# A change to a kernel

A Trainium2 kernel in raw Bass. Each change is traced through the code before it is run; then its result is given, and at the end why.

## The inputs

From the reference program:

~~~python
kernel_name = 'mk_flamingo_gated_d1_seqx_r4_2a2c68'
~~~

The reference program's inputs, by name, type and shape:

~~~text
x: float32 [4, 1024, 256]
ctx_1024: float32 [4, 77, 256]
g_xattn: float32 [1]
g_ffn: float32 [1]
L0_xattn_W_q: float32 [256, 256]
L0_xattn_b_q: float32 [256]
L0_xattn_W_k: float32 [256, 256]
L0_xattn_b_k: float32 [256]
L0_xattn_W_v: float32 [256, 256]
L0_xattn_b_v: float32 [256]
L0_xattn_W_o: float32 [256, 256]
L0_xattn_b_o: float32 [256]
L0_ffn_ln_g: float32 [256]
L0_ffn_ln_b: float32 [256]
L0_ffn_Wr: float32 [256, 7]
L0_ffn_W1: float32 [7, 256, 1024]
L0_ffn_W3: float32 [7, 256, 1024]
L0_ffn_W2: float32 [7, 1024, 256]
L0_ffn_W1s: float32 [256, 1024]
L0_ffn_W3s: float32 [256, 1024]
L0_ffn_W2s: float32 [1024, 256]
~~~

## The kernel

This version passes the check below. Parts that the changes do not touch are left out, as marked.

~~~python
from contextlib import ExitStack
import concourse.bass as bass
import concourse.mybir as mybir
F32 = mybir.dt.float32
F32R = mybir.dt.float32r
I32 = mybir.dt.int32
U32 = mybir.dt.uint32
ALU = mybir.AluOpType
ACT = mybir.ActivationFunctionType
AX = mybir.AxisListType
P = 128
B, S, D = 4, 1024, 256
SK = 77
H, DH = 16, 16
FF = 1024
E = 7
# ... lines 17 to 19 left out
N = 512
TT = N // P
NB = T // N
KD = D // P
NF = FF // P
NPAIR = H // 2
NG = H // 4
RT = 122
NR = CAP // RT
HALF = CAP // 2
NTT = T // P
NSL = E * NR
WCOLS = KD * FF
# ... lines 33 to 41 stand in the diff
TABLE_AT = 4
NSTEP0 = WCOLS // PIECE
MAX_HEADS = ((0, 6), (6, 12), (12, 16))
class Turn:
# ... lines 46 to 48 left out
    def at(self, n):
        return isinstance(self.n, int) and self.n == n
    def next(self):
# ... lines 52 to 69 stand in the diff
    nxt("transpose_x")
    do("attention_hi", b)
    up(1)
# ... lines 73 to 78 stand in the diff
    nxt("maxima", 0)
    up(3)
# ... lines 81 to 89 left out
    nxt("maxima", 2)
    down(4)
    down(5)
# ... lines 93 to 107 stand in the diff
        do("up", e, n)
    def down(n, e=f):
        do("down", e, n)
# ... lines 111 to 151 left out
    do("shared_out", b)
def token_blocks(eng, steps):
    def do(step, *args):
# ... lines 155 to 168 stand in the diff
    period(do, Turn(NB // 2 - 2, 1))
    period(do, Turn(NB // 2 - 1, 0))
    last_period(do, end)
# ... lines 172 to 185 left out
        self.eng, self.sem, self.base, self.k = eng, sem, base, 0
# ... lines 187 to 191 left out
def build(nc, a, out):
# ... lines 193 to 198 left out
    AR = sb("split_operands", [P, 142 * KB], F32R)
# ... lines 200 to 208 left out
    W0 = ar(0, 2, 3, WCOLS)
    W1_ = ar(48, 2, 3, WCOLS)
# ... lines 211 to 217 stand in the diff
    hTs = [ar(130, 2, KD, N), ar(106, 2, KD, N)]
    gT = ar(114, 2, RING, N)
    ctx_s = ar(114, 2, KD, B * SK)
    k_s = ar(119, 2, KD, B * SK)
    xe = [ar(130, 2, KD, CAP), ar(96, 2, KD, CAP)]
    wrs = sb("router_split", [P, KD, 2 * E], F32R)
    mtr = sb("row_max_T", [H, N], F32R)
# ... lines 225 to 234 left out
    xb = [af(0, TT, D), af(4, TT, D)]
    prob = [af(8, 2, N), af(12, 2, N)]
    vst = af(16, 2, 2, 4, P)
    vall = af(24, B, D)
    x1 = [af(28, TT, D), af(32, TT, D)]
    zb = af(36, TT, D)
    att = zb.rearrange("p a b -> p (a b)").rearrange("p (k n) -> p k n", k=KD)
# ... lines 242 to 249 left out
    watt_stage = af(8, 4, 2 * D)
    sh_stage = [af(32, WCOLS // 2), af(40, WCOLS // 2), gf.rearrange("p a n -> p (a n)")]
    ctx_f = af(36, KD, B, SK)
    ident = sb("ident", [P, P])
# ... lines 254 to 256 left out
    lgs = sb("logits_T", [2 * E, N])
    tbo = sb("gated_bias_o", [P, D])
    bvb = sb("bias_v", [SK, D])
    bq = sb("bias_q", [P, KD])
    bk = sb("bias_k", [P, KD])
    lng = sb("ln_gain", [P, KD])
    lnb = sb("ln_bias", [P, KD])
    wrf = sb("router_raw", [P, KD, E])
    gx = sb("gate_x", [P, 1])
    gy = sb("gate_f", [P, 1])
    tgx = sb("tanh_gate_x", [P, 1])
    tgf = sb("tanh_gate_f", [P, 1])
    passed = sb("all_set", [P, 1])
# ... lines 270 to 274 left out
    mx = sb("row_max", [P, TT, H])
# ... lines 276 to 281 left out
    bank = [ctx.enter_context(nc.psum_tensor(f"bank{j}", [P, 512], F32)) for j in range(8)]
    kscr = nc.dram_tensor("k_scratch", (2, D, B * SK), F32).ap()
    zscr = nc.dram_tensor("z_scratch", (T, D), F32).ap()
    at = {}
# ... lines 286 to 290 left out
        at[region_kb] = off + n
# ... lines 292 to 303 left out
    r_steps = rt(24, NR)
# ... lines 305 to 311 stand in the diff
    scores_ready exp_done pv_done recip_done attn_done ah_ready al_ready oproj_ready x1_ready mv2_ready rstd2_pre rstd2_ready
    z_ready z_stored zT_ready hh_ready hf_ready hl_ready lg_ready lgs_ready lgT_ready lg_done
# ... lines 314 to 317 left out
    sig = {n: sem(n) for n in names}
    stage_loaded = [sig["stage_loaded0"], sig["stage_loaded1"]]
    shared_loaded = [sig[f"shared_loaded{j}"] for j in range(3)]
    x_loaded = [sig["x_loaded0"], sig["x_loaded1"]]
    out_stored = [sig["out_stored0"], sig["out_stored1"]]
    x_rows = a["x"].rearrange("b s d -> (b s) d").rearrange("(n t p) d -> n p t d", t=TT, p=P)
# ... lines 324 to 332 left out
           a["L0_ffn_W2s"].rearrange("(k p) d -> p k d", p=P)]
# ... lines 334 to 372 stand in the diff
            m, part = h // 2, h % 2
            kk = wsv[m].shape[1] // 2
            sp.dma_start(sh_stage[h % 3].rearrange("p (k f) -> p k f", k=kk), wsv[m][:, part * kk:(part + 1) * kk])\
# ... lines 376 to 384 stand in the diff
                sp.wait_ge(sig["zeros_ready"], 1)
# ... lines 386 to 392 stand in the diff
                    for w in range(2):
                        sp.dma_start(kst[base + 16 * w:base + 16 * w + 16, :, w, :].bitcast(F32), ks[part, w, :, :, bt, :])\
# ... lines 395 to 406 stand in the diff
                sp.dma_start(qst[96:112, r0:r1, :].bitcast(F32),
                             mtr[:, :].bitcast(F32).unsqueeze(1).broadcast_to([H, r1 - r0, N])).then_inc(loaded, 16)
        def store_z(b):
            sp.wait_ge(sig["z_ready"], (b.n + 1) * TT)
            sp.dma_start(z_rows[b.n], zb).then_inc(sig["z_stored"], 16)
            if not (b.at(NB - 2) or b.at(NB - 1)):
                sp.dma_start(xb[b.c], x_rows[b.n + 2]).then_inc(x_loaded[b.c], 16)
        def store_out(b):
# ... lines 415 to 418 left out
        def load_weights(e):
            for j in range(3):
                sp.wait_ge(sig["wsplit_lo"], (e.n * 3 + 3 + j) * NSTEP0)
                buf, _ = matrix(e, j)
                sp.dma_start(stage[buf].rearrange("p (k f) -> p k f", k=wv[j].shape[2]), wv[j][e.n])\
                  .then_inc(stage_loaded[buf], 16)
        def expert(e):
            if not e.at(E - 1):
                load_weights(e.next())
        def first_weights(b):
# ... lines 429 to 436 stand in the diff
        sp.wait_ge(sig["scattered"], 16 * NR * E)
    @block.gpsimd
    def _(pool):
        st = Steps(pool, sig["pool_const"], 0)
        def do(ins):
            st.did(ins)
            st.wait()
        pool.sem_inc(sig["ye_free"], 1)
        do(pool.memset(ident[:, :], 0.0))
# ... lines 446 to 456 stand in the diff
                              pattern=[[1, P]], channel_multiplier=-1))
        do(pool.memset(vst[0:SK], 0.0))
# ... lines 459 to 466 stand in the diff
            apart(pool)
            pool.tensor_scalar(vs[0][:, :], mv[0][:, :, 1], EPS, None, ALU.add).then_inc(sig["rstd_pre"], 1)
# ... lines 469 to 471 left out
            pool.wait_ge(sig["tbo_ready"], 1)
            for t in range(TT):
                pool.tensor_tensor(xb[b.c][:, t], xb[b.c][:, t], tbo[:, :], ALU.add).then_inc(sig["xb_ready"], 1)
# ... lines 475 to 484 stand in the diff
                        src = vall[0:SK, b.i, :].rearrange("t (g w j d) -> t g w j d", g=2, w=2, j=4)[:, :, par, j, :]
                        pool.tensor_copy(vst[0:SK, :, par, j, val_at(par, j):val_at(par, j) + DH], src)\
                            .then_inc(sig["vst_ready"], 1)
                        pool.wait_ge(sig["vst_ready"], b.i * 8 + par * 4 + j + 1)
        def norm2(b):
# ... lines 490 to 527 left out
        def gather(n):
            pool.wait_ge(sig["gather_idx"], n)
            apart(pool)
            for t in range(NR):
                pool.indirect_dma_start(xg[0:RT, t, :], None, zscr,
                                        bass.IndirectOffsetOnAxis(ap=gidx[0:RT, t:t + 1].bitcast(U32), axis=0))\
# ... lines 534 to 540 stand in the diff
        def expert(e):
            if not e.at(E - 1):
                pool.wait_ge(sig["xeT_ready"], (e.n + 1) * 2 * KD)
                gather(e.n + 2)
            for half in range(2):
                pool.wait_ge(sig["acc_done"], T // P + (e.n * 2 + half + 1) * (NR // 2))
                apart(pool)
                for t in range(half * NR // 2, (half + 1) * NR // 2):
                    pool.indirect_dma_start(out2, bass.IndirectOffsetOnAxis(ap=sidx[e.c][0:RT, t:t + 1].bitcast(U32), axis=0),
                                            ye[0:RT, t, :], None, bounds_check=T - 1, oob_is_err=False,
                                            compute_op=ALU.add).then_inc(sig["scattered"], 16)
            pool.wait_ge(sig["scattered"], (e.n + 1) * NR * 16)
            pool.sem_inc(sig["ye_free"], 1)
# ... lines 554 to 580 stand in the diff
                act.copy(xT[:, 0, k], bank[6 + k][:, :]).then_inc(sig["xh_ready"], 1)
# ... lines 582 to 592 stand in the diff
                act.wait_ge(sig["pv_done"], b.n * NPAIR + p - 1)
            for w in range(2):
                last = act.activation(prob[p % 2][0:SK, w], bank[2 * (p % 2) + w][0:SK, :], ACT.Exp, scale=DH ** -0.5)
            last.then_inc(sig["exp_done"], 1)
        def first_scores(b):
            for p in range(2):
                exps(b, p)
# ... lines 600 to 610 stand in the diff
                act.activation(hTs[b.c][:, 0, k], bank[3 + k][:, :], ACT.Identity, bias=lnb[:, k:k + 1],
                               scale=lng[:, k:k + 1]).then_inc(sig["hh_ready"], 1)
        def logits(b):
            act.wait_ge(sig["lg_ready"], b.n + 1)
            act.copy(lgs[:, :], bank[5][0:2 * E, :]).then_inc(sig["lgs_ready"], 1)
# ... lines 616 to 618 left out
        def up(b, f):
# ... lines 620 to 649 left out
        def place(k):
            if k == 1:
                first_pieces(3)
        def store_last(b):
            if b.at(NB - 1):
                act.wait_ge(sig["acc_done"], NB * TT)
                act.dma_start(out_rows[b.n], x1[b.c]).then_inc(out_stored[b.c], 16)
# ... lines 657 to 666 stand in the diff
            for n in range(2 * NF + 1):
                if n < 2 * NF:
                    act.wait_ge(sig["a_ready"], base + n + 1)
                    if n >= 2:
                        act.wait_ge(sig["gmul_done"], base + n - 1)
                    act.activation(sil[n % 2][:, 0:HALF], bank[2 * (n % 2)][:, 0:HALF], ACT.Silu)\
                       .then_inc(sig["sil_done"], 1)
                if n >= 1:
                    act.wait_ge(sig["gmul_done"], base + n)
                    act.copy(gT[:, 0, (n - 1) % RING, 0:HALF], gf[:, (n - 1) % 2, 0:HALF]).then_inc(sig["gh_ready"], 1)
                if not e.at(E - 1) and n < NPIECE:
                    split_piece(e.next(), n)
                if not e.at(E - 1) and n in XT_AT:
                    xe_hi(e.next(), XT_AT.index(n))
# ... lines 681 to 714 stand in the diff
            st.wait()
            apart(dve)
            for t in range(TT):
                last = dve.bn_aggr(mv[which][:, t], stt[which][:, t])
# ... lines 719 to 721 left out
        def norm(b):
# ... lines 723 to 733 left out
        def transpose_x(b):
            for k in range(KD):
                dve.wait_ge(sig["xh_ready"], b.n * KD + k + 1)
                dve.tensor_tensor(xT[:, 1, k], bank[6 + k][:, :], xT[:, 0, k].bitcast(F32), ALU.subtract)\
                   .then_inc(sig["xl_ready"], 1)
# ... lines 739 to 746 stand in the diff
            for j, (h0, h1) in enumerate(MAX_HEADS):
                last = dve.tensor_reduce(mx[:, t, h0:h1],
                                         bank[3 + j][:, 0:(h1 - h0) * SK].rearrange("p (h t) -> p h t", t=SK), AX.X, ALU.max)
            last.then_inc(sig["m_done"], 1)
        def scores(b):
            dve.wait_ge(sig["z_stored"], b.n * 16)
            for g in range(NG):
                dve.wait_ge(sig["pv_done"], b.n * NPAIR + 2 * g + 2)
                dve.wait_ge(sig["hl_ready"], b.n * KD)
                dve.wait_ge(sig["attn_done"], b.n * NG + g)
                va, dn = (slice(0, 64), slice(64, 128)) if g % 2 == 0 else (slice(64, 128), slice(0, 64))
                dve.reciprocal(rc[va, :], bank[4 + g % 2][dn, :]).then_inc(sig["recip_done"], 1)
# ... lines 759 to 764 stand in the diff
            dve.wait_ge(out_stored[b.c], b.i * 16 + 16 * b.c)
            for t in range(TT):
                dve.wait_ge(sig["oproj_ready"], b.n * TT + t + 1)
                dve.scalar_tensor_tensor(out=x1[b.c][:, t], in0=bank[3 + t % 3][:, 0:D], scalar=tgx[:, 0:1],
                                         in1=xb[b.c][:, t], op0=ALU.mult, op1=ALU.add).then_inc(sig["x1_ready"], 1)
            dve.wait_ge(sig["x1_ready"], (b.n + 1) * TT)
# ... lines 771 to 773 left out
        def norm2(b):
# ... lines 775 to 815 left out
        def do(ins):
            rst.did(ins)
            rst.wait()
# ... lines 819 to 892 left out
        def xe_lo(e, g):
            k, half = g % KD, g // KD
            cols = slice(half * HALF, (half + 1) * HALF)
# ... lines 896 to 901 left out
            dve.tensor_tensor(xe[e.c][:, 1, k, cols], hf[:, 0:HALF], xe[e.c][:, 0, k, cols].bitcast(F32), ALU.subtract)\
               .then_inc(sig["xe_lo"], 1)
# ... lines 904 to 913 stand in the diff
            dve.tensor_copy(gw[e.c][0:RT, :], tabw[0:RT, bass.ds(e.n * NR, NR)]).then_inc(sig["gw_ready"], 1)
        def split_piece(e, n):
            m, j = n // 4, n % 4
            buf, _ = matrix(e, m)
            dve.wait_ge(sig["wsplit_hi"], e.n * NPIECE + 4 * NSTEP0 + n + 1)
            w = W1_ if e.c == 0 else W0
            cols = slice(j * PIECE, (j + 1) * PIECE)
# ... lines 921 to 959 left out
    def _(pe):
        def three(o, lhs, rhs, first, last):
# ... lines 962 to 985 stand in the diff
                        pe.wait_ge(sig["xn_ready"], b.n * TT + t + 1)
                    mm = pe.transpose(bank[6 + k][:, t * P:(t + 1) * P], xn[:, t, k * P:(k + 1) * P], ident[:, :])
# ... lines 988 to 994 stand in the diff
                    mm = three(bank[4 + m][:, :], [wat[:, j, 0, k, m * P:(m + 1) * P] for j in range(2)],
                               [xT[:, j, k] for j in range(2)], k == 0, k == KD - 1)
# ... lines 997 to 1024 stand in the diff
            pe.wait_ge(sig["exp_done"], b.n * NPAIR + p + 1)
            for w in range(2):
                h = 2 * p + w
                g, j = h // 4, h % 4
                mm = pe.matmul(bank[4 + g % 2][:, :], vst[0:SK, g // 2, g % 2, j, :], prob[p % 2][0:SK, w],
                               start=(j == 0), stop=(j == 3))
# ... lines 1031 to 1047 stand in the diff
                pe.wait_ge(sig["exp_done"], b.n * NPAIR + p - 1)
                pair_scores(b, p)
                pv(b, p - 1)
# ... lines 1051 to 1061 stand in the diff
            if not b.at(NB - 1):
                pe.wait_ge(sig["m_done"], (b.n + 1) * TT + 1)
            for k in range(KD):
                for t in range(TT):
                    if k == 0:
                        pe.wait_ge(sig["z_ready"], b.n * TT + t + 1)
                    mm = pe.transpose(bank[3 + k][:, t * P:(t + 1) * P], zb[:, t, k * P:(k + 1) * P], ident[:, :])
                mm.then_inc(sig["zT_ready"], 1)
        def logits(b):
# ... lines 1071 to 1073 left out
            for k in range(KD):
                for j in range(2):
                    mm = pe.matmul(bank[5][0:2 * E, :], wrs[:, k, :], hTs[b.c][:, j, k], start=(k + j == 0),
                                   stop=(k + j == 2))
            mm.then_inc(sig["lg_ready"], 1)
        def logits_T(b):
            pe.wait_ge(sig["lgs_ready"], b.n + 1)
            apart(pe)
            for t in range(TT):
                mm = pe.transpose(bank[3][:, 16 * t:16 * t + 2 * E], lgs[:, t * P:(t + 1) * P], ident[0:2 * E, 0:2 * E])
            mm.then_inc(sig["lgT_ready"], 1)
        def up(b, f):
            if b.at(0) and f == 0:
                pe.wait_ge(sig["wsplit_lo"], 4 * NSTEP0)
            for w, ready in ((0, sig["a_ready"]), (1, sig["b_ready"])):
# ... lines 1089 to 1092 left out
                for k in range(KD):
                    mm = three(bank[(2 * f + w) % 3][:, :],
# ... lines 1095 to 1097 left out
        def down(b, f):
            pe.wait_ge(sig["gl_ready"], b.n * NF + f + 1)
            for t in range(TT):
                o = bank[6 + t // 2][:, t % 2 * D:t % 2 * D + D]
                lhs = [gT[:, j, f % RING, t * P:(t + 1) * P] for j in range(2)]
                rhs = [W0[:, j, 2, f * D:(f + 1) * D] for j in range(2)]
                pe.matmul(o, lhs[0], rhs[0], start=(f == 0 and t % 2 == 0), stop=False, skip_group_check=True)
                pe.matmul(o, lhs[0], rhs[1], start=False, stop=False, skip_group_check=True)
                mm = pe.matmul(o, lhs[1], rhs[0], start=False, stop=(f == NF - 1), skip_group_check=True)
                if f == NF - 1:
                    mm.then_inc(sig["acc_ready"], 1)
# ... lines 1109 to 1121 left out
        def xpose(e, g):
# ... lines 1123 to 1127 left out
            for t in range(NR // 2):
                mm = pe.transpose(ps[:, t * RT:(t + 1) * RT], xg[0:RT, half * (NR // 2) + t, k * P:(k + 1) * P],
                                  ident[0:RT, 0:RT])
            mm.then_inc(sig["xeT_ready"], 1)
# ... lines 1132 to 1138 stand in the diff
        def expert(e):
            base = NB * NF + e.n * 2 * NF
            w = W1_ if e.c == 0 else W0
            def down(n):
                half, f = n // NF, n % NF
                pe.wait_ge(sig["gl_ready"], base + n + 1)
                if f == 0:
                    pe.wait_ge(sig["acc_done"], T // P + (e.n * 2 + half) * (NR // 2))
                for t in range(NR // 2):
                    mm = three(bank[4 + t][0:RT, 0:D], [gT[:, j, n % RING, t * RT:(t + 1) * RT] for j in range(2)],
                               [w[:, j, 2, f * D:(f + 1) * D] for j in range(2)], f == 0, f == NF - 1)
                    if f == NF - 1:
                        mm.then_inc(sig["acc_ready"], 1)
# ... lines 1152 to 1184 left out
    for name, src in [*INS.items(), *((n, n) for n in SAME)]:
# ... lines 1186 to 1195 left out
~~~

## The check

Each version is built for the chip and then run in the instruction-level simulator with its race detector on. The run must end, and the outputs must be finite and agree with the reference within bounds. A version can fail by a data race, a semaphore race, a deadlock, NaN or inf, wrong values, a read of memory that it has not written, or a refusal by the build. The simulator fills memory that was never written with NaN and refuses most reads of bytes that still belong to an earlier tile.

## Change 1, to the kernel above

~~~diff
--- before.py
+++ after.py
@@ -33,9 +33,10 @@
 PIECE = 512
 NPIECE = 3 * WCOLS // PIECE
 RING = 4
-NCONST = 11
+NCONST = 9
 NQST = 13
 XE_BANK = (3, 4, 5, 1)
+MT_BANK = (3, 6)
 XT_AT = (6, 8, 10, 12)
 OHB = 4
 OHV = 8
@@ -52,18 +53,46 @@
         return Turn(self.i, 1) if self.c == 0 else Turn(self.i + 1, 0)
     def prev(self):
         return Turn(self.i, 0) if self.c == 1 else Turn(self.i - 1, 1)
-def period(do, b, first=False):
+def first_period(do, b):
+    n = b.next()
+    do("project_keys")
+    do("norm", b)
+    do("keys_lo")
+    do("transpose_x", b)
+    do("queries", b)
+    do("norm", n)
+    do("project_values")
+    do("keys", b)
+    do("stack", b)
+    do("transpose_x", n)
+    do("queries", n)
+    for t in range(TT):
+        do("maxima", b, t)
+    do("maxima_T", b)
+    do("stack_maxima", b)
+    for t in range(TT):
+        do("maxima", n, t)
+    do("first_scores", b)
+    do("maxima_T", n)
+    do("scores", b)
+    do("stack", n)
+    do("stack_maxima", n)
+    do("first_scores", n)
+    do("attention_hi", b)
+    do("project", b)
+    do("norm2", b)
+    do("transpose_z", b)
+    do("norm", n.next())
+    do("logits", b)
+    do("logits_T", b)
+def period(do, b):
     n, f = b.next(), b.prev()
     def nxt(step, *args):
         do(step, n, *args)
     def up(k):
-        if first:
-            do("split_shared", k)
-        else:
-            do("up", f, k)
+        do("up", f, k)
     def down(k):
-        if not first:
-            do("down", f, k)
+        do("down", f, k)
     nxt("keys")
     do("scores", b)
     up(0)
@@ -73,6 +102,7 @@
     up(2)
     do("project", b)
     nxt("queries")
+    nxt("stack")
     do("norm2", b)
     down(0)
     down(1)
@@ -93,15 +123,14 @@
     nxt("maxima", 3)
     up(7)
     nxt("maxima_T")
-    if not first:
-        down(6)
-        do("last_hidden", f)
+    nxt("stack_maxima")
+    down(6)
+    do("last_hidden", f)
     nxt("first_scores")
     if not b.at(NB - 2):
         do("norm", n.next())
-    if not first:
-        down(7)
-        do("shared_out", f)
+    down(7)
+    do("shared_out", f)
 def last_period(do, b):
     f = b.prev()
     def up(n, e=f):
@@ -155,14 +184,7 @@
         if step in steps:
             steps[step](*args)
     start, end = Turn(0, 0), Turn(NB // 2 - 1, 1)
-    for step in ("keys", "norm", "transpose_x", "queries"):
-        do(step, start)
-    do("norm", start.next())
-    for t in range(TT):
-        do("maxima", start, t)
-    do("maxima_T", start)
-    do("first_scores", start)
-    period(do, start, first=True)
+    first_period(do, start)
     with eng.Fori(0, NB // 2 - 2) as i:
         period(do, Turn(i, 1))
         period(do, Turn(i + 1, 0))
@@ -211,7 +233,6 @@
     wat = ar(48, 2, 4, KD, D)
     xT = ar(64, 2, KD, N)
     qT = ar(72, 2, KD, N)
-    aT = qT
     qst = ar(80, NPAIR, N)
     kst = ar(96, NPAIR, 2, SK)
     kbd = ar(101, KD, 8, SK)
@@ -305,7 +326,7 @@
     r_row = rc[:, 0:OHB * RT].rearrange("p (a b) -> p a b", a=OHB)
     r_val = [rt(36, OHV, 2, NSL), rt(44, OHV, 2, NSL)]
     assert at[16] <= 8 * KB and at[24] <= 4 * KB and at[36] <= 4 * KB
-    names = """passed consts_loaded stage_loaded0 stage_loaded1 shared_loaded0 shared_loaded1 shared_loaded2 x_loaded0 x_loaded1 ident_ready zeros_ready pool_const
+    names = """passed consts_loaded ctx_loaded wk_loaded wq_loaded stage_loaded0 stage_loaded1 shared_loaded0 shared_loaded1 shared_loaded2 x_loaded0 x_loaded1 ident_ready zeros_ready ones_ready pool_const
     tanh_done wsplit_hi wsplit_lo tbo_ready ctx_hi ctx_lo wr_hi wr_ready kps_ready k_hi k_lo k_stored vps_ready v_ready
     mv_ready rstd_pre rstd_ready xn_ready xb_ready xT_ready xh_ready xl_ready q_ready qh_ready ql_ready
     qst_loaded qst_rest_loaded kst_loaded kbd_loaded vst_ready m_ready m_done mT_ready mtr_ready
@@ -334,39 +355,31 @@
     def matrix(e, m):
         buf = (e.c + m) % 2
         order = [(0, 0), (0, 2), (1, 1)] if buf == 0 else [(0, 1), (1, 0), (1, 2)]
-        before = 64 if buf == 0 else 0
+        before = 32 if buf == 0 else 0
         return buf, (e.i * 3 + order.index((e.c, m)) + 1) * 16 + before
+    def q_of(b):
+        return hTs[0] if b.at(0) else qT
     def apart(eng):
         eng.sem_inc(sig["passed"], 1)
     block = ctx.enter_context(nc.Block())
     @block.sync
     def _(sp):
-        n_const = 0
-        def const(dst, src, small=False):
-            nonlocal n_const
-            n_const += 1
-            sp.dma_start(dst, src, allow_slow_non_contiguous=small).then_inc(sig["consts_loaded"], 16)
         sp.sem_inc(out_stored[1], 16)
-        for c in range(2):
-            sp.dma_start(xb[c], x_rows[c]).then_inc(x_loaded[c], 16)
-        for j, w in enumerate(("WqT", "WkT", "WvT", "WoT")):
-            sp.dma_start(watt_stage[:, j], a[w].rearrange("(k p) d -> p k d", p=P)).then_inc(stage_loaded[0], 16)
         for k in range(KD):
-            const(ctx_f[:, k], a["ctxT"].rearrange("b (k p) t -> k p b t", p=P)[k])
-        const(bq[:, :], a["L0_xattn_b_q"].rearrange("(k p) -> p k", p=P), small=True)
-        const(bk[:, :], a["L0_xattn_b_k"].rearrange("(k p) -> p k", p=P), small=True)
-        const(lng[:, :], a["L0_ffn_ln_g"].rearrange("(k p) -> p k", p=P), small=True)
-        const(lnb[:, :], a["L0_ffn_ln_b"].rearrange("(k p) -> p k", p=P), small=True)
-        const(wrf[:, :, :], a["L0_ffn_Wr"].rearrange("(k p) e -> p k e", p=P))
-        const(bvb[:, :], a["L0_xattn_b_v"].partition_broadcast(SK))
-        const(tbo[:, :], a["L0_xattn_b_o"].partition_broadcast(P))
-        const(gx[:, :], a["g_xattn"].partition_broadcast(P))
-        const(gy[:, :], a["g_ffn"].partition_broadcast(P))
-        assert n_const == NCONST
-        sp.wait_ge(sig["k_lo"], KD)
-        for j in range(2):
-            sp.dma_start(kscr[j].rearrange("(k p) t -> p k t", p=P), k_s[:, j].bitcast(F32)).then_inc(sig["k_stored"], 16)
-        sp.wait_ge(sig["k_stored"], 32)
+            sp.dma_start(ctx_f[:, k], a["ctxT"].rearrange("b (k p) t -> k p b t", p=P)[k]).then_inc(sig["ctx_loaded"], 16)
+        def load_attention(j, loaded):
+            sp.dma_start(watt_stage[:, j], a[("WqT", "WkT", "WvT", "WoT")[j]].rearrange("(k p) d -> p k d", p=P))\
+              .then_inc(loaded, 16)
+        load_attention(1, sig["wk_loaded"])
+        sp.dma_start(xb[0], x_rows[0]).then_inc(x_loaded[0], 16)
+        load_attention(0, sig["wq_loaded"])
+        sp.dma_start(xb[1], x_rows[1]).then_inc(x_loaded[1], 16)
+        for j in (2, 3):
+            load_attention(j, stage_loaded[0])
+        def project_keys():
+            sp.wait_ge(sig["k_lo"], KD)
+            for j in range(2):
+                sp.dma_start(kscr[j].rearrange("(k p) t -> p k t", p=P), k_s[:, j].bitcast(F32)).then_inc(sig["k_stored"], 16)
         def load_shared(h):
             if h >= 3:
                 sp.wait_ge(sig["wsplit_lo"], NSTEP0 + 2 * (h - 2))
@@ -376,9 +389,10 @@
               .then_inc(shared_loaded[h % 3], 16)
         for h in range(3):
             load_shared(h)
-        def split_shared(k):
-            if 1 <= k <= 3:
-                load_shared(k + 2)
+        def load_more_shared(b):
+            if b.at(0):
+                for h in range(3, 6):
+                    load_shared(h)
         def load_keys(b):
             if b.c == 0:
                 bt = b.i
@@ -386,7 +400,9 @@
                 sp.wait_ge(sig["m_done"], b.n * TT)
                 kd = kscr.rearrange("s (g j d) (b t) -> s j d g b t", g=KD, j=8, b=B)
                 for j in range(8):
-                    sp.dma_start(kbd[16 * j:16 * j + 16, :, j, :].bitcast(F32), kd[0, j, :, :, bt, :]).then_inc(sig["kbd_loaded"], 16)
+                    src = k_s[16 * j:16 * j + 16, 0, :, 0:SK].bitcast(F32) if b.at(0) else kd[0, j, :, :, bt, :]
+                    sp.dma_start(kbd[16 * j:16 * j + 16, :, j, :].bitcast(F32), src).then_inc(sig["kbd_loaded"], 16)
+                sp.wait_ge(sig["k_stored"], 32)
                 sp.wait_ge(sig["scores_ready"], b.n * NPAIR)
                 ks = kscr.rearrange("s (r w d) (b t) -> s w d r b t", w=2, d=DH, b=B)
                 for base, part in ((0, 0), (32, 0), (64, 1)):
@@ -395,12 +411,14 @@
                           .then_inc(sig["kst_loaded"], 16)
         def stack_queries(b):
             sp.wait_ge(sig["qh_ready"], (b.n + 1) * KD)
+            if b.at(1):
+                sp.wait_ge(sig["scores_ready"], NPAIR)
             for r in range(4):
                 for base in (0, 64):
-                    sp.dma_start(qst[base:base + 32, r::4, :].bitcast(F32), qT[32 * r:32 * r + 32, 0].bitcast(F32)).then_inc(sig["qst_loaded"], 16)
+                    sp.dma_start(qst[base:base + 32, r::4, :].bitcast(F32), q_of(b)[32 * r:32 * r + 32, 0].bitcast(F32)).then_inc(sig["qst_loaded"], 16)
             sp.wait_ge(sig["ql_ready"], (b.n + 1) * KD)
             for r in range(4):
-                sp.dma_start(qst[32:64, r::4, :].bitcast(F32), qT[32 * r:32 * r + 32, 1].bitcast(F32)).then_inc(sig["qst_loaded"], 16)
+                sp.dma_start(qst[32:64, r::4, :].bitcast(F32), q_of(b)[32 * r:32 * r + 32, 1].bitcast(F32)).then_inc(sig["qst_loaded"], 16)
         def stack_maxima(b):
             sp.wait_ge(sig["mtr_ready"], b.n + 1)
             for r0, r1, loaded in ((0, 2, sig["qst_loaded"]), (2, NPAIR, sig["qst_rest_loaded"])):
@@ -429,8 +447,9 @@
             store_z(b)
             if b.at(NB - 1):
                 load_weights(Turn(0, 0))
-        token_blocks(sp, {"keys": load_keys, "queries": stack_queries, "maxima_T": stack_maxima, "norm2": first_weights,
-                          "split_shared": split_shared, "shared_out": store_out})
+        token_blocks(sp, {"project_keys": project_keys, "keys": load_keys, "stack": stack_queries,
+                          "stack_maxima": stack_maxima, "norm2": first_weights, "scores": load_more_shared,
+                          "shared_out": store_out})
         with_experts(sp, expert)
         for c in range(2):
             sp.wait_ge(out_stored[c], 16 * NB // 2 + 16 * c)
@@ -446,11 +465,11 @@
         pool.affine_select(out=ident[:, :], in_=ident[:, :], compare_op=ALU.not_equal, fill=1.0, base=0,
                            pattern=[[-1, P]], channel_multiplier=1).then_inc(sig["ident_ready"], 1)
         do(pool.memset(kbd.bitcast(F32), 0.0))
-        do(pool.memset(kst.bitcast(F32), 0.0))
         kneg = kst[96:112].rearrange("p a b t -> p (a b) t")
+        do(pool.memset(kst[96:112].bitcast(F32), 0.0))
         do(pool.affine_select(out=kneg, in_=kneg.bitcast(F32), compare_op=ALU.not_equal, fill=-1.0, base=0,
                               pattern=[[-1, H], [0, SK]], channel_multiplier=1))
-        do(pool.memset(qst.bitcast(F32), 0.0))
+        pool.memset(passed[:, :], 0.0).then_inc(sig["zeros_ready"], 1)
         do(pool.memset(nhalf[:, :], -0.5))
         do(pool.memset(mones[:, :], 1.0))
         do(pool.affine_select(out=lower[:, :], in_=mones[:, :], compare_op=ALU.is_gt, fill=0.0, base=0,
@@ -459,8 +478,7 @@
         for par in range(2):
             for j in range(4):
                 do(pool.memset(vst[0:SK, :, par, j, den_at(par, j):den_at(par, j) + DH], 1.0))
-        pool.memset(passed[:, :], 0.0).then_inc(sig["zeros_ready"], 1)
-        pool.wait_ge(sig["v_ready"], B)
+        pool.memset(passed[:, :], 0.0).then_inc(sig["ones_ready"], 1)
         def norm(b):
             pool.wait_ge(sig["rstd_ready"], b.n)
             pool.wait_ge(sig["mv_ready"], b.n + 1)
@@ -475,10 +493,13 @@
         def attention_lo(b):
             for k in range(KD):
                 pool.wait_ge(sig["ah_ready"], b.n * KD + k + 1)
+                aT = q_of(b)
                 pool.tensor_tensor(aT[:, 1, k], att[:, k], aT[:, 0, k].bitcast(F32), ALU.subtract)\
                     .then_inc(sig["al_ready"], 1)
         def stationary_values(b):
             if b.c == 0:
+                if b.at(0):
+                    pool.wait_ge(sig["v_ready"], B)
                 pool.wait_ge(sig["pv_done"], b.n * NPAIR)
                 for par in range(2):
                     for j in range(4):
@@ -534,7 +555,7 @@
                     .then_inc(sig["gathered"], 16)
         def first_gather():
             gather(1)
-        token_blocks(pool, {"norm": norm, "scores": attention_lo, "transpose_x": stationary_values, "norm2": norm2,
+        token_blocks(pool, {"norm": norm, "scores": attention_lo, "stack": stationary_values, "norm2": norm2,
                             "choose": route_const, "slots": onehot_values, "table": first_gather})
         for c in range(2):
             pool.wait_ge(out_stored[c], 16 * NB // 2 + 16 * c)
@@ -554,27 +575,48 @@
         with_experts(pool, expert)
     @block.scalar
     def _(act):
-        act.wait_ge(sig["consts_loaded"], 16 * NCONST)
-        act.activation(tgx[:, :], gx[:, :], ACT.Tanh).then_inc(sig["tanh_done"], 1)
-        act.activation(tgf[:, :], gy[:, :], ACT.Tanh).then_inc(sig["tanh_done"], 1)
-        act.copy(ctx_s[:, 0], ctx_f.rearrange("p k b t -> p k (b t)")).then_inc(sig["ctx_hi"], 1)
-        act.copy(wrs[:, :, 0:E], wrf[:, :, :]).then_inc(sig["wr_hi"], 1)
-        def split_hi(dst_hi, m, piece, src):
-            act.copy(dst_hi, src).then_inc(sig["wsplit_hi"], 1)
-        act.wait_ge(stage_loaded[0], 64)
-        for j in range(NSTEP0):
-            split_hi(wat[:, 0, j], 0, j, watt_stage[:, j])
-        for k in range(KD):
-            act.wait_ge(sig["kps_ready"], k + 1)
-            act.activation(k_s[:, 0, k], bank[k][:, 0:B * SK], ACT.Identity, bias=bk[:, k:k + 1])\
-               .then_inc(sig["k_hi"], 1)
-        def split_shared(k):
-            for n in range(2 * k, min(2 * k + 2, NPIECE)):
-                m, j, h = n // 4, n % 4, n // 2
-                if n % 2 == 0:
-                    act.wait_ge(shared_loaded[h % 3], 16 * (h // 3 + 1))
-                split_hi(W0[:, 0, m, j * PIECE:(j + 1) * PIECE], m, j,
-                         sh_stage[h % 3][:, n % 2 * PIECE:(n % 2 + 1) * PIECE])
+        n_const = 0
+        def const(dst, src, small=False):
+            nonlocal n_const
+            n_const += 1
+            act.dma_start(dst, src, allow_slow_non_contiguous=small).then_inc(sig["consts_loaded"], 16)
+        const(bk[:, :], a["L0_xattn_b_k"].rearrange("(k p) -> p k", p=P), small=True)
+        const(bq[:, :], a["L0_xattn_b_q"].rearrange("(k p) -> p k", p=P), small=True)
+        const(lng[:, :], a["L0_ffn_ln_g"].rearrange("(k p) -> p k", p=P), small=True)
+        const(lnb[:, :], a["L0_ffn_ln_b"].rearrange("(k p) -> p k", p=P), small=True)
+        const(wrf[:, :, :], a["L0_ffn_Wr"].rearrange("(k p) e -> p k e", p=P))
+        const(bvb[:, :], a["L0_xattn_b_v"].partition_broadcast(SK))
+        const(tbo[:, :], a["L0_xattn_b_o"].partition_broadcast(P))
+        const(gx[:, :], a["g_xattn"].partition_broadcast(P))
+        const(gy[:, :], a["g_ffn"].partition_broadcast(P))
+        assert n_const == NCONST
+        def split_attention(j):
+            act.copy(wat[:, 0, j], watt_stage[:, j]).then_inc(sig["wsplit_hi"], 1)
+        def project_keys():
+            act.wait_ge(sig["ctx_loaded"], 16 * KD)
+            act.copy(ctx_s[:, 0], ctx_f.rearrange("p k b t -> p k (b t)")).then_inc(sig["ctx_hi"], 1)
+            act.wait_ge(sig["wk_loaded"], 16)
+            split_attention(1)
+            act.wait_ge(sig["wq_loaded"], 16)
+            split_attention(0)
+            act.wait_ge(sig["consts_loaded"], 16 * NCONST)
+            act.activation(tgx[:, :], gx[:, :], ACT.Tanh).then_inc(sig["tanh_done"], 1)
+            act.activation(tgf[:, :], gy[:, :], ACT.Tanh).then_inc(sig["tanh_done"], 1)
+            for k in range(KD):
+                act.wait_ge(sig["kps_ready"], k + 1)
+                act.activation(k_s[:, 0, k], bank[k][:, 0:B * SK], ACT.Identity, bias=bk[:, k:k + 1])\
+                   .then_inc(sig["k_hi"], 1)
+        def project_values():
+            act.wait_ge(stage_loaded[0], 32)
+            for j in (2, 3):
+                split_attention(j)
+            act.copy(wrs[:, :, 0:E], wrf[:, :, :]).then_inc(sig["wr_hi"], 1)
+        def split_shared(h):
+            act.wait_ge(shared_loaded[h % 3], 16 * (h // 3 + 1))
+            for j in range(2):
+                m, col = h // 2, (h % 2 * 2 + j) * PIECE
+                act.copy(W0[:, 0, m, col:col + PIECE], sh_stage[h % 3][:, j * PIECE:(j + 1) * PIECE])\
+                   .then_inc(sig["wsplit_hi"], 1)
         def transpose_x(b):
             for k in range(KD):
                 act.wait_ge(sig["xT_ready"], b.n * KD + k + 1)
@@ -582,11 +624,14 @@
         def queries(b):
             for k in range(KD):
                 act.wait_ge(sig["q_ready"], b.n * KD + k + 1)
-                act.activation(qT[:, 0, k], bank[4 + k][:, :], ACT.Identity, bias=bq[:, k:k + 1])\
+                act.activation(q_of(b)[:, 0, k], bank[4 + k][:, :], ACT.Identity, bias=bq[:, k:k + 1])\
                    .then_inc(sig["qh_ready"], 1)
         def maxima_T(b):
             act.wait_ge(sig["mT_ready"], b.n + 1)
-            act.copy(mtr[:, :], bank[3][0:H, :]).then_inc(sig["mtr_ready"], 1)
+            if b.at(1):
+                act.wait_ge(sig["qst_loaded"], 16 * NQST)
+                act.wait_ge(sig["qst_rest_loaded"], 16)
+            act.copy(mtr[:, :], bank[MT_BANK[b.at(1)]][0:H, :]).then_inc(sig["mtr_ready"], 1)
         def exps(b, p):
             act.wait_ge(sig["scores_ready"], b.n * NPAIR + p + 1)
             if p >= 2:
@@ -600,11 +645,13 @@
         def scores(b):
             for p in range(2, NPAIR):
                 exps(b, p)
+                if b.at(0):
+                    split_shared(p - 2)
             act.wait_ge(sig["attn_done"], b.n * NG + 2)
-            act.copy(aT[:, 0, 0], att[:, 0]).then_inc(sig["ah_ready"], 1)
+            act.copy(q_of(b)[:, 0, 0], att[:, 0]).then_inc(sig["ah_ready"], 1)
         def attention_hi(b):
             act.wait_ge(sig["attn_done"], (b.n + 1) * NG)
-            act.copy(aT[:, 0, 1], att[:, 1]).then_inc(sig["ah_ready"], 1)
+            act.copy(q_of(b)[:, 0, 1], att[:, 1]).then_inc(sig["ah_ready"], 1)
         def transpose_z(b):
             for k in range(KD):
                 act.wait_ge(sig["zT_ready"], b.n * KD + k + 1)
@@ -657,10 +704,11 @@
         def first_tokens():
             for g in range(4):
                 xe_hi(Turn(0, 0), g)
-        token_blocks(act, {"first_scores": first_scores, "scores": scores, "attention_hi": attention_hi,
+        token_blocks(act, {"project_keys": project_keys, "project_values": project_values,
+                           "first_scores": first_scores, "scores": scores, "attention_hi": attention_hi,
                            "transpose_x": transpose_x, "queries": queries, "maxima_T": maxima_T,
                            "transpose_z": transpose_z, "logits": logits, "up": up, "last_hidden": last_hidden,
-                           "split_shared": split_shared, "choose": choose, "count": count, "place": place,
+                           "choose": choose, "count": count, "place": place,
                            "first_tokens": first_tokens, "shared_out": store_last})
         def expert(e):
             base = NB * NF + e.n * 2 * NF
@@ -681,34 +729,40 @@
         with_experts(act, expert)
     @block.vector
     def _(dve):
-        dve.wait_ge(sig["tanh_done"], 2)
-        dve.tensor_scalar(tbo[:, :], tbo[:, :], tgx[:, 0:1], None, ALU.mult).then_inc(sig["tbo_ready"], 1)
-        dve.wait_ge(sig["ctx_hi"], 1)
-        dve.tensor_tensor(ctx_s[:, 1], ctx_f.rearrange("p k b t -> p k (b t)"), ctx_s[:, 0].bitcast(F32),
-                          ALU.subtract).then_inc(sig["ctx_lo"], 1)
-        dve.wait_ge(sig["wr_hi"], 1)
-        dve.tensor_tensor(wrs[:, :, E:2 * E], wrf[:, :, :], wrs[:, :, 0:E].bitcast(F32), ALU.subtract)\
-           .then_inc(sig["wr_ready"], 1)
-        for j in range(NSTEP0):
-            dve.wait_ge(sig["wsplit_hi"], j + 1)
+        def split_attention(n, j):
+            dve.wait_ge(sig["wsplit_hi"], n + 1)
             dve.tensor_tensor(wat[:, 1, j], watt_stage[:, j], wat[:, 0, j].bitcast(F32), ALU.subtract)\
                .then_inc(sig["wsplit_lo"], 1)
-        for k in range(KD):
-            dve.wait_ge(sig["k_hi"], k + 1)
-            dve.scalar_tensor_tensor(out=k_s[:, 1, k], in0=bank[k][:, 0:B * SK], scalar=bk[:, k:k + 1],
-                                     in1=k_s[:, 0, k].bitcast(F32), op0=ALU.add, op1=ALU.subtract)\
-               .then_inc(sig["k_lo"], 1)
-        for b in range(B):
-            dve.wait_ge(sig["vps_ready"], b + 1)
-            dve.tensor_tensor(vall[0:SK, b], bank[2 + b % 2][0:SK, 0:D], bvb[:, :], ALU.add)\
-               .then_inc(sig["v_ready"], 1)
-        def split_shared(k):
-            for n in range(2 * k, min(2 * k + 2, NPIECE)):
-                m, j, h = n // 4, n % 4, n // 2
-                cols = slice(j * PIECE, (j + 1) * PIECE)
-                dve.wait_ge(sig["wsplit_hi"], NSTEP0 + n + 1)
-                dve.tensor_tensor(W0[:, 1, m, cols], sh_stage[h % 3][:, n % 2 * PIECE:(n % 2 + 1) * PIECE],
-                                  W0[:, 0, m, cols].bitcast(F32), ALU.subtract).then_inc(sig["wsplit_lo"], 1)
+        def project_keys():
+            dve.wait_ge(sig["ctx_hi"], 1)
+            dve.tensor_tensor(ctx_s[:, 1], ctx_f.rearrange("p k b t -> p k (b t)"), ctx_s[:, 0].bitcast(F32),
+                              ALU.subtract).then_inc(sig["ctx_lo"], 1)
+            split_attention(0, 1)
+            split_attention(1, 0)
+        def keys_lo():
+            for k in range(KD):
+                dve.wait_ge(sig["k_hi"], k + 1)
+                dve.scalar_tensor_tensor(out=k_s[:, 1, k], in0=bank[k][:, 0:B * SK], scalar=bk[:, k:k + 1],
+                                         in1=k_s[:, 0, k].bitcast(F32), op0=ALU.add, op1=ALU.subtract)\
+                   .then_inc(sig["k_lo"], 1)
+            dve.wait_ge(sig["tanh_done"], 2)
+            dve.tensor_scalar(tbo[:, :], tbo[:, :], tgx[:, 0:1], None, ALU.mult).then_inc(sig["tbo_ready"], 1)
+        def project_values():
+            split_attention(2, 2)
+            split_attention(3, 3)
+            dve.wait_ge(sig["wr_hi"], 1)
+            dve.tensor_tensor(wrs[:, :, E:2 * E], wrf[:, :, :], wrs[:, :, 0:E].bitcast(F32), ALU.subtract)\
+               .then_inc(sig["wr_ready"], 1)
+            for b in range(B):
+                dve.wait_ge(sig["vps_ready"], b + 1)
+                dve.tensor_tensor(vall[0:SK, b], bank[2 + b % 2][0:SK, 0:D], bvb[:, :], ALU.add)\
+                   .then_inc(sig["v_ready"], 1)
+        def split_shared(h):
+            for j in range(2):
+                m, col = h // 2, (h % 2 * 2 + j) * PIECE
+                dve.wait_ge(sig["wsplit_hi"], NSTEP0 + 2 * h + j + 1)
+                dve.tensor_tensor(W0[:, 1, m, col:col + PIECE], sh_stage[h % 3][:, j * PIECE:(j + 1) * PIECE],
+                                  W0[:, 0, m, col:col + PIECE].bitcast(F32), ALU.subtract).then_inc(sig["wsplit_lo"], 1)
         def norm_stats(st, which, src, ready):
             for t in range(TT):
                 st.did(dve.bn_stats(stt[which][:, t], src[:, t]))
@@ -739,8 +793,8 @@
         def queries(b):
             for k in range(KD):
                 dve.wait_ge(sig["qh_ready"], b.n * KD + k + 1)
-                dve.scalar_tensor_tensor(out=qT[:, 1, k], in0=bank[4 + k][:, :], scalar=bq[:, k:k + 1],
-                                         in1=qT[:, 0, k].bitcast(F32), op0=ALU.add, op1=ALU.subtract)\
+                dve.scalar_tensor_tensor(out=q_of(b)[:, 1, k], in0=bank[4 + k][:, :], scalar=bq[:, k:k + 1],
+                                         in1=q_of(b)[:, 0, k].bitcast(F32), op0=ALU.add, op1=ALU.subtract)\
                    .then_inc(sig["ql_ready"], 1)
         def maxima(b, t):
             dve.wait_ge(sig["m_ready"], b.n * TT + t + 1)
@@ -759,6 +813,9 @@
                 dve.wait_ge(sig["recip_done"], b.n * NG + g + 1)
                 dve.tensor_tensor(att[va, g // 2], bank[4 + g % 2][va, :], rc[va, :], ALU.mult)\
                    .then_inc(sig["attn_done"], 1)
+                if b.at(0) and g < 3:
+                    for h in (2 * g, 2 * g + 1):
+                        split_shared(h)
         def project(b):
             st = Steps(dve, sig["dve_s2"], b.n * 7)
             dve.wait_ge(sig["xb_ready"], (b.n + 1) * TT)
@@ -904,10 +961,10 @@
         def first_tokens():
             for g in range(4):
                 xe_lo(Turn(0, 0), g)
-        token_blocks(dve, {"norm": norm, "scores": scores, "transpose_x": transpose_x, "project": project,
+        token_blocks(dve, {"project_keys": project_keys, "keys_lo": keys_lo, "project_values": project_values, "norm": norm, "scores": scores, "transpose_x": transpose_x, "project": project,
                            "queries": queries, "norm2": norm2, "transpose_z": transpose_z, "logits_T": logits_T,
                            "maxima": maxima, "up": up, "last_hidden": last_hidden, "shared_out": shared_out,
-                           "split_shared": split_shared, "choose": choose, "count": count,
+                           "choose": choose, "count": count,
                            "slots": slots, "place": place, "table": table, "first_tokens": first_tokens})
         def index_now(e):
             dve.tensor_copy(sidx[e.c][0:RT, :], tabs[0:RT, bass.ds(e.n * NR, NR)]).then_inc(sig["sidx_ready"], 1)
@@ -962,24 +1019,26 @@
             pe.matmul(o, lhs[0], rhs[0], start=first, stop=False)
             pe.matmul(o, lhs[0], rhs[1], start=False, stop=False)
             return pe.matmul(o, lhs[1], rhs[0], start=False, stop=last)
-        pe.wait_ge(sig["ctx_lo"], 1)
-        pe.wait_ge(sig["wsplit_lo"], NSTEP0)
-        for m in range(KD):
-            for k in range(KD):
-                last = three(bank[m][:, 0:B * SK], [wat[:, j, 1, k, m * P:(m + 1) * P] for j in range(2)],
-                             [ctx_s[:, j, k] for j in range(2)], k == 0, k == KD - 1)
-            last.then_inc(sig["kps_ready"], 1)
-        for b in range(B):
-            if b >= 2:
-                pe.wait_ge(sig["v_ready"], b - 1)
-            for k in range(KD):
-                last = three(bank[2 + b % 2][0:SK, 0:D], [ctx_s[:, j, k, b * SK:(b + 1) * SK] for j in range(2)],
-                             [wat[:, j, 2, k] for j in range(2)], k == 0, k == KD - 1)
-            last.then_inc(sig["vps_ready"], 1)
-        pe.wait_ge(sig["ident_ready"], 1)
-        pe.wait_ge(sig["k_lo"], KD)
-        pe.wait_ge(sig["v_ready"], B)
+        def project_keys():
+            pe.wait_ge(sig["ctx_lo"], 1)
+            pe.wait_ge(sig["wsplit_lo"], 1)
+            for m in range(KD):
+                for k in range(KD):
+                    last = three(bank[m][:, 0:B * SK], [wat[:, j, 1, k, m * P:(m + 1) * P] for j in range(2)],
+                                 [ctx_s[:, j, k] for j in range(2)], k == 0, k == KD - 1)
+                last.then_inc(sig["kps_ready"], 1)
+        def project_values():
+            pe.wait_ge(sig["wsplit_lo"], NSTEP0 - 1)
+            for b in range(B):
+                if b >= 2:
+                    pe.wait_ge(sig["v_ready"], b - 1)
+                for k in range(KD):
+                    last = three(bank[2 + b % 2][0:SK, 0:D], [ctx_s[:, j, k, b * SK:(b + 1) * SK] for j in range(2)],
+                                 [wat[:, j, 2, k] for j in range(2)], k == 0, k == KD - 1)
+                last.then_inc(sig["vps_ready"], 1)
         def transpose_x(b):
+            if b.at(0):
+                pe.wait_ge(sig["ident_ready"], 1)
             for k in range(KD):
                 for t in range(TT):
                     if k == 0:
@@ -988,7 +1047,11 @@
                 mm.then_inc(sig["xT_ready"], 1)
         def queries(b):
             pe.wait_ge(sig["xl_ready"], (b.n + 1) * KD)
-            if not b.at(0):
+            if b.at(0):
+                pe.wait_ge(sig["wsplit_lo"], 2)
+            elif b.at(1):
+                pe.wait_ge(sig["ql_ready"], KD)
+            else:
                 pe.wait_ge(sig["x1_ready"], b.n * TT - 1)
             for m in range(KD):
                 for k in range(KD):
@@ -997,28 +1060,37 @@
                 mm.then_inc(sig["q_ready"], 1)
         def maxima(b, t):
             if t == 0:
-                pe.wait_ge(sig["x1_ready"], b.n * TT)
-                pe.wait_ge(sig["ql_ready"], (b.n + 1) * KD)
+                if not b.at(0) and not b.at(1):
+                    pe.wait_ge(sig["x1_ready"], b.n * TT)
+                if b.at(0):
+                    pe.wait_ge(sig["v_ready"], B)
+                    pe.wait_ge(sig["ql_ready"], 2 * KD)
+                elif b.at(1):
+                    pe.wait_ge(sig["mtr_ready"], 1)
+                else:
+                    pe.wait_ge(sig["ql_ready"], (b.n + 1) * KD)
                 if b.c == 0:
                     pe.wait_ge(sig["kbd_loaded"], (b.i + 1) * 128)
             else:
                 pe.wait_ge(sig["m_done"], b.n * TT + t)
-            if t == 1 and not b.at(0):
+            if t == 1 and not b.at(0) and not b.at(1):
                 pe.wait_ge(sig["lg_done"], b.n)
             for j, (h0, h1) in enumerate(MAX_HEADS):
                 for k in range(KD):
                     g0, g1 = max(h0, 8 * k), min(h1, 8 * k + 8)
                     if g0 < g1:
-                        mm = pe.matmul(bank[3 + j][:, (g0 - h0) * SK:(g1 - h0) * SK], qT[:, 0, k, t * P:(t + 1) * P],
+                        mm = pe.matmul(bank[3 + j][:, (g0 - h0) * SK:(g1 - h0) * SK], q_of(b)[:, 0, k, t * P:(t + 1) * P],
                                        kbd[:, k, g0 - 8 * k:g1 - 8 * k, :], start=True, stop=True)
             mm.then_inc(sig["m_ready"], 1)
         def maxima_T(b):
             pe.wait_ge(sig["m_done"], (b.n + 1) * TT)
             for t in range(TT):
-                mm = pe.transpose(bank[3][0:H, t * P:(t + 1) * P], mx[:, t], ident[:, :])
+                mm = pe.transpose(bank[MT_BANK[b.at(1)]][0:H, t * P:(t + 1) * P], mx[:, t], ident[:, :])
             mm.then_inc(sig["mT_ready"], 1)
         def pv(b, p):
             if p == 0:
+                if b.at(0):
+                    pe.wait_ge(sig["ones_ready"], 1)
                 pe.wait_ge(sig["vst_ready"], (b.i + 1) * 8)
             if p % 2 == 0 and p >= 4:
                 pe.wait_ge(sig["attn_done"], b.n * NG + p // 2 - 1)
@@ -1031,17 +1103,21 @@
             mm.then_inc(sig["pv_done"], 1)
         def pair_scores(b, p):
             for w in range(2):
-                mm = pe.matmul(bank[2 * (p % 2) + w][0:SK, :], kst[:, p, w, :], qst[:, p, :], start=True, stop=True)
+                mm = pe.matmul(bank[2 * (p % 2) + w][0:SK, :], kst[0:112, p, w, :], qst[0:112, p, :], start=True, stop=True)
             mm.then_inc(sig["scores_ready"], 1)
         def first_scores(b):
             pe.wait_ge(sig["qst_loaded"], (b.n + 1) * 16 * NQST)
             if b.c == 0:
                 pe.wait_ge(sig["kst_loaded"], (b.i + 1) * 96)
+            if b.at(0):
+                pe.wait_ge(sig["m_done"], 2 * TT)
             if not (b.at(0) or b.at(1)):
                 pe.wait_ge(sig["gmul_done"], (b.n - 1) * NF)
             for p in range(2):
                 pair_scores(b, p)
         def scores(b):
+            if b.at(1):
+                pe.wait_ge(sig["lg_done"], 1)
             pv(b, 0)
             pe.wait_ge(sig["qst_rest_loaded"], (b.n + 1) * 16)
             for p in range(2, NPAIR):
@@ -1051,11 +1127,13 @@
             pv(b, NPAIR - 1)
         def project(b):
             pe.wait_ge(sig["al_ready"], (b.n + 1) * KD)
+            if b.at(0):
+                pe.wait_ge(sig["exp_done"], NPAIR + 2)
             for t in range(TT):
                 if t >= 3:
                     pe.wait_ge(sig["x1_ready"], b.n * TT + t - 2)
                 for k in range(KD):
-                    mm = three(bank[3 + t % 3][:, 0:D], [aT[:, j, k, t * P:(t + 1) * P] for j in range(2)],
+                    mm = three(bank[3 + t % 3][:, 0:D], [q_of(b)[:, j, k, t * P:(t + 1) * P] for j in range(2)],
                                [wat[:, j, 3, k] for j in range(2)], k == 0, k == KD - 1)
                 mm.then_inc(sig["oproj_ready"], 1)
         def transpose_z(b):
@@ -1132,7 +1210,7 @@
         def first_tokens():
             for g in range(4):
                 xpose(Turn(0, 0), g)
-        token_blocks(pe, {"transpose_x": transpose_x, "queries": queries, "maxima": maxima, "maxima_T": maxima_T,
+        token_blocks(pe, {"project_keys": project_keys, "project_values": project_values, "transpose_x": transpose_x, "queries": queries, "maxima": maxima, "maxima_T": maxima_T,
                           "first_scores": first_scores, "scores": scores, "project": project, "transpose_z": transpose_z, "logits": logits,
                           "logits_T": logits_T, "up": up, "down": down, "count": count, "place": place,
                           "first_tokens": first_tokens})
~~~

### Trace

1. The diff, in order.
 - Constants: `NCONST` 11→9, new `MT_BANK = (3, 6)`.
 - Schedule: new `first_period`, which interleaves blocks 0 and 1; `period` gains `stack` and `stack_maxima`.
 - `aT` is removed; `q_of(b)` is `hTs[0]` for block 0 and `qT` otherwise.
 - New semaphores `ctx_loaded wk_loaded wq_loaded ones_ready`; `before` 64→32.
 - SP: loads reordered, `project_keys` store, shared loads 3..5 moved to `scores`, block 0 `kbd` loaded from `k_s`, `stack` split from `queries` and `stack_maxima` from `maxima_T`.
 - Pool: the memset of all of `kst` becomes `kst[96:112]`; the `qst` memset is gone; `zeros_ready` is earlier; `v_ready` wait moves.
 - ACT: constant DMAs, attention splits, `mtr` from bank 3 or 6, shared splits inside `scores`.
 - DVE: startup cut into steps.
 - PE: startup cut into steps, new waits, pair scores contract over rows `0:112`.

2. Constants and staging counts. ACT issues bk, bq, lng, lnb, wrf, bvb, tbo, gx, gy: nine, so `consts_loaded` reaches 144 = 16*9. `stage_loaded[0]` receives j = 2, 3, which is 32, and `before` is 32, so the expert totals follow. Closed.

3. Attention splits. ACT issues weights 1, 0, 2, 3, making `wsplit_hi` 1, 2, 3, 4. DVE calls `split_attention(0, 1)`, `(1, 0)`, `(2, 2)`, `(3, 3)`, waiting for 1, 2, 3, 4 in that same order. PE takes WkT at `wsplit_lo` 1, WqT at 2, WvT at `NSTEP0 - 1` = 3. These agree if NSTEP0 is 4: WCOLS = 2*1024 = 2048, divided by 512, is 4. WoT's split is the fourth; PE reaches `project` only after DVE attention work that follows it in DVE order. Closed.

4. Is block 0's `kbd` load ordered and correctly shaped? SP's `project_keys` waits `k_lo` for KD = 2, so both parts of `k_s` are final. The source `k_s[16*j:16*j+16, 0, :, 0:SK]` is [16, 2, 77], as is `kbd[16*j:16*j+16, :, j, :]`. The `zeros_ready` wait comes before, and the kbd memset went through `do`, which waits. Later readers of `kscr` wait `k_stored` 32. The Trainium skill's DMA page says that a dependent DMA needs the full completion count; it is there. Closed.

5. Banks in the first period. Keys use banks 0 and 1, values 2 and 3, transposes 6 and 7, queries 4 and 5. `transpose_x(1)` follows `queries(0)`, which waited `xl_ready` 2, so banks 6 and 7 were read out. `queries(1)` waits `ql_ready` 2 before it rewrites 4 and 5. `maxima(0, 0)` waits `v_ready` 4 and `ql_ready` 4 before banks 3 to 5. `maxima(1, 0)` waits `mtr_ready` 1, which protects both bank 3 and `mx`. `first_scores(0)` waits `m_done` 8 before the later pv use of 4 and 5. `maxima_T(1)` uses bank 6, last read by the `xl` of block 1, and `queries(1)` waited for that. No conflict is visible.

6. `xT` and `q_of(0)`. `transpose_x(1)` rewrites `xT` on ACT only after `xT_ready` exceeds 2; PE issues those transposes after `queries(0)`. The PE page says that matmuls complete in program order, so the reads are finished. `hTs[0]` spans KB 130 to 138 and is not `qT` at 72 to 80, so both blocks' queries coexist. Attention output overwrites `hTs[0]` after `attn_done` 2, which follows the maxima and the stack DMAs through `qst_loaded`. Closed.

7. Could `mtr` or `qst` be overwritten early? ACT's copy for block 1 waits `qst_loaded` 16*13 = 208 (8 + 4 + 1 DMAs) and `qst_rest_loaded` 16, so both reads of the first `mtr` have landed. `stack(1)` waits `scores_ready` 8, all pairs of block 0. PE issues `first_scores(0)` before `maxima_T(1)`, and ACT's `exps` of pairs 0 and 1 precede its `maxima_T(1)`, so there is no cycle. `first_scores(1)` wants 416. Closed.

8. Who writes every byte of `qst[0:112, p, :]`? Rows 0 to 31 and 64 to 95 come from the high queries, 32 to 63 from the low ones, each with `r::4` for r in 0..3, covering pairs 0 to 7. Rows 96 to 111 come from `mtr`, pairs 0 and 1 by the first DMA and 2 to 7 by the second. All 112 rows are written, so dropping the `qst` memset is sound with the `0:112` bound.

9. Does the same hold for `kst[0:112, p, w, :]`? The loads are `kst[base + 16 * w:base + 16 * w + 16, :, w, :]` for base 0, 32, 64.
 - base 0, w = 0: rows 0 to 15, plane 0. w = 1: rows 16 to 31, plane 1.
 - base 32: rows 32 to 47 in plane 0, rows 48 to 63 in plane 1.
 - base 64: rows 64 to 79 in plane 0, rows 80 to 95 in plane 1.
 Plane 0 therefore gets nothing on rows 16 to 31, 48 to 63 and 80 to 95; plane 1 gets nothing on rows 0 to 15, 32 to 47 and 64 to 79. Those are the zeros that keep one head's keys off the other head's query rows. They came from `pool.memset(kst.bitcast(F32), 0.0)`, which is removed. Its replacement `pool.memset(kst[96:112].bitcast(F32), 0.0)` covers only the rows of `kneg`.

10. Could another view write those bytes first? `kst` takes 8*2*77*4 = 4928 bytes from KB 96, ending before 101. `kbd` starts at 101, so its memset misses. `W1_` is 48 KB from 48 and ends at 96. `qst` is 16 KB from 80 and ends at 96. `hTs[1]` starts at 106. `xe[1]` starts at 96 but belongs to the expert phase. No added line elsewhere writes `kst`. The bytes remain as at power-up in the simulator, NaN.

11. Following pair 0, w = 0: `pe.matmul(bank[0][0:SK, :], kst[0:112, 0, 0, :], qst[0:112, 0, :], ...)` contracts over rows 16 to 31, whose stationary values are NaN and whose moving values are real queries. Every score in the bank becomes NaN. ACT then exponentiates it into `prob[0]`, and pv, the reciprocal and x1 inherit it. The `kst_loaded` wait of 96 is met by the six DMAs, so nothing stalls before.

12. Remaining places. Shared splits: SP loads 3 to 5 wait `wsplit_lo` 4 + 2*(h-2) = 6, 8, 10; DVE supplies two per h after group g, and ACT's `split_shared(p - 2)` for p = 2..7 gives h = 0..5. DVE split 0 follows group 0's attention, which needs pair 1's pv; ACT handles pairs 2 and 3 independently. ACT's h = 3 waits only for SP's third load, which needs h = 0's lows, available after group 0. No cycle. `vst`: `ones_ready` is waited by PE before pv(0). Closed.

13. Weighing. The ordering work holds wherever it was traced. The missing zeros of `kst` are certain on every schedule and are met at the first pair score. The root is unwritten memory, and in this simulator it should show as NaN in the scores, on the way to the output; a report as an unwritten read is the near alternative. The forecast is NaN.

Verdict before the run: it produces NaN or inf (chance of passing: 4 in 100).

### Result

The version read memory that it had not written, or went out of bounds.

~~~text
RuntimeError: Attempt to read data for sbuf tensor split_operands (id: 6) accessed memory that's partially uninitialized
~~~

## Trying a fix

Step 9 found this fault. The named tensor `split_operands` is `AR`, from which `kst` is likely carved. "Partially uninitialized" fits planes whose loaded rows alternate with unwritten ones. The repair must zero those rows before `zeros_ready`; the narrowed `kst[96:112]` memset is the place.

~~~diff
--- before.py
+++ after.py
@@ -467,5 +467,5 @@
         do(pool.memset(kbd.bitcast(F32), 0.0))
         kneg = kst[96:112].rearrange("p a b t -> p (a b) t")
-        do(pool.memset(kst[96:112].bitcast(F32), 0.0))
+        do(pool.memset(kst.bitcast(F32), 0.0))
         do(pool.affine_select(out=kneg, in_=kneg.bitcast(F32), compare_op=ALU.not_equal, fill=-1.0, base=0,
                               pattern=[[-1, H], [0, SK]], channel_multiplier=1))
~~~

The memset again covers every row of `kst`, so both planes hold zeros wherever the six DMAs leave gaps. It stays under `do`, before the `kneg` select and before `zeros_ready`, which SP awaits before loading, so no count changes. `qst` needs no fill, since its 112 rows are all written. The remaining risk is a fault hidden behind the first score matmul, in the reordered first period. Chance of passing: 84 in 100.

The patched version failed with a data race.

~~~text
PsumBankConflict: PSUM bank conflict (core 0): DVE READ(bank3) and the earlier PE WRITE(bank3) both use PSUM bank 3, partitions 0-31, and nothing orders them: the earlier instruction is PE instruction #200 and engine DVE is only synchronized with PE instructions through #192. Two engines may not access one 2048-byte PSUM bank within the same 32-partition quadrant at the same time, reads included and whether or not their bytes overlap (here partitions 0-76 on PE and 0-127 on DVE): the bank is one single-ported RAM per partition and the hardware does not arbitrate. On trn2 the NEFF runs to completion and NRT reports TRAINIUM_NC_ERROR_TYPE_PSUM_COLLISION (NRT_EXEC_COMPLETED_WITH_ERR, code 1004), a colliding read can return corrupted data and a colliding Activation or DVE write is mostly dropped; measured for every pairing of a PE write, an Activation read or write and a DVE read or write in one block, clean across quadrants and across banks. Order the two with a semaphore wait, or put them on different banks. (neuron-cc's scheduler fences such pairs, in a pass concourse does not run; Ti
~~~

### A second try, on top of the first

The unwritten read is gone; a bank conflict that it hid now shows. The message's tail is cut. Counting PE's matmuls and transposes only, `logits_T` of block 0 ends at #192, and #200 is block 1's `pair_scores(b, 3)` with `w` = 1, which writes `bank[3][0:SK]`. DVE's 128-partition read is likely block 0's transposed logits. The change guards this with `if b.at(1):` in PE's `scores`, but block 1's scores run inside `Fori` as `Turn(i, 1)`. There `n` is likely symbolic, so `at`, which demands an `int`, drops the wait. The repair can emit it inside the loop: every block waits for `b.n`, the same count that `maxima` uses. The other added `at(1)` tests run in `first_period`.

~~~diff
--- before.py
+++ after.py
@@ -1117,6 +1117,5 @@
                 pair_scores(b, p)
         def scores(b):
-            if b.at(1):
-                pe.wait_ge(sig["lg_done"], 1)
+            pe.wait_ge(sig["lg_done"], b.n)
             pv(b, 0)
             pe.wait_ge(sig["qst_rest_loaded"], (b.n + 1) * 16)
~~~

Block 1 now waits for one `lg_done`, which DVE should give after its bank 3 reads and before its own `scores`, so no cycle is apparent. Block 0 waits for zero; later blocks met the same count at `maxima` step 1. The next increment needs PE logits issued after this wait, so the count is safe. The risks are that a left-out line increments `lg_done` before the last read, or that another fault lies later in the loop. Chance of passing: 80 in 100.

The patched version passed the check.

The last run confirms both patches together, and the patched version was not run on a chip. No run tested the `lg_done` wait without the wider memset. The second patch cures the order: the wait is emitted for every block. That DVE's last bank 3 read precedes `lg_done`, and that `n` is symbolic, rest on left-out lines. The memset's narrowing is given up, and block 1's first `pv`, on bank 4, also waits; a wait before pair 3's scores would suffice.

## Why change 1 failed

The deciding rule comes from the check: a version can fail by a read of memory that it has not written, as this matmul's read of `kst` did. Before the change, the memset of the whole `kst` protected the blocks that no key load writes. A chip could be harmed too, because the code needs zeros there: leftover SBUF contents other than zero would multiply real queries and spoil the scores (not run).

The second fault follows another rule, given by the second message and by the Trainium skill's page on PSUM: two engines that use one bank and quadrant need an order between them, whatever bytes they touch. Before the change, `maxima` of block 1 waited for `lg_done` at `t == 1`, ahead of that block's scores. The change moves those maxima before block 0's logits and exempts block 1 with `not b.at(1)`. The substitute wait in `scores` stood under a test that needs an int, and so did not reach the loop.

The trace in hindsight. The trace found the cause of the first fault, but its predicted outcome was wrong: the simulator refused the read. Step 9 decided the cause, with step 10 excluding other writers.

Step 13 is false: "in this simulator it should show as NaN in the scores". The run ended with an error for uninitialized memory. Step 11's "Every score in the bank becomes NaN" and "ACT then exponentiates it" fall with it, if the first pair's matmul is the one that stopped.

Step 12 is false: "ACT's h = 3 waits only for SP's third load". Loads start at h = 0, so h = 3 is the fourth; its threshold of 6 was right.

Step 8's conclusion is borne out in the simulator: the patched version also omits the `qst` memset.

The trace also missed a second fault. It never asked whether the new `b.at(1)` wait in PE's `scores` is emitted inside the loop, and step 5 followed the banks through the first period only.

To carry over. When a memset of a whole operand is narrowed, list the rows that each load writes in every plane and compare them with the rows the matmul contracts over. Blocks that only the memset filled may be structural zeros. When a wait is put under a test of the block number, check that the test can be true where that block's code is traced, above all inside a loop.
